# A change to a kernel

A Trainium2 kernel in raw Bass. Each change is traced through the code before it is run; then its result is given, and at the end why.

## The inputs

From the reference program:

~~~python
kernel_name = 'mk_decoder_preln_d2_seqx_r8_0bd736'
~~~

The reference program's inputs, by name, type and shape:

~~~text
x: float32 [16, 256, 128]
ctx_512: float32 [16, 64, 64]
L0_attn_in_proj_w: float32 [512, 128]
L0_attn_conv_w: float32 [256, 1, 4]
L0_attn_conv_b: float32 [256]
L0_attn_x_proj_w: float32 [40, 256]
L0_attn_dt_proj_w: float32 [256, 8]
L0_attn_dt_proj_b: float32 [256]
L0_attn_A_log: float32 [256, 16]
L0_attn_D: float32 [256]
L0_attn_out_proj_w: float32 [128, 256]
L0_attn_gate_w: float32 [8, 128]
L0_attn_w1: float32 [8, 512, 128]
L0_attn_w2: float32 [8, 128, 512]
L0_xattn_Wk: float32 [128, 128]
L0_xattn_bk: float32 [128]
L0_xattn_Wq: float32 [128, 128]
L0_xattn_bq: float32 [128]
L0_xattn_Wv: float32 [128, 128]
L0_xattn_bv: float32 [128]
L0_xattn_Wck: float32 [64, 128]
L0_xattn_bck: float32 [128]
L0_xattn_Wcq: float32 [128, 128]
L0_xattn_bcq: float32 [128]
L0_xattn_Wcv: float32 [64, 128]
L0_xattn_bcv: float32 [128]
L0_xattn_Wp: float32 [128, 128]
L0_xattn_bp: float32 [128]
L0_ffn_clip_x: float32 [1]
L0_ffn_clip_down: float32 [1]
L0_ffn_w_gate: float32 [352, 128]
L0_ffn_w_up: float32 [352, 128]
L0_ffn_w_down: float32 [128, 352]
L1_attn_w_in: float32 [128, 128]
L1_attn_w_out: float32 [128, 128]
L1_attn_w_gate: float32 [128, 128]
L1_attn_b_gate: float32 [128]
L1_attn_log_decay: float32 [64]
L1_attn_frequency: float32 [64]
L1_attn_coupling: float32 [4, 16, 16]
L1_attn_w_mlp1: float32 [512, 128]
L1_attn_b_mlp1: float32 [512]
L1_attn_w_mlp2: float32 [128, 512]
L1_attn_b_mlp2: float32 [128]
L1_attn_ln1_g: float32 [128]
L1_attn_ln1_b: float32 [128]
L1_attn_ln2_g: float32 [128]
L1_attn_ln2_b: float32 [128]
L1_xattn_ln1_g: float32 [128]
L1_xattn_ln1_b: float32 [128]
L1_xattn_ln2_g: float32 [128]
L1_xattn_ln2_b: float32 [128]
L1_xattn_a1_wq: float32 [16, 128, 32]
L1_xattn_a1_wk: float32 [16, 128, 32]
L1_xattn_a1_wv: float32 [16, 128, 32]
L1_xattn_a1_li1_w: float32 [512, 128]
L1_xattn_a1_li1_b: float32 [128]
L1_xattn_a1_lnx_g: float32 [128]
L1_xattn_a1_lnx_b: float32 [128]
L1_xattn_a1_lny_g: float32 [128]
L1_xattn_a1_lny_b: float32 [128]
L1_xattn_a1_ln3_g: float32 [128]
L1_xattn_a1_ln3_b: float32 [128]
L1_xattn_a1_li2_w: float32 [128, 512]
L1_xattn_a1_li2_b: float32 [512]
L1_xattn_a1_li3_w: float32 [512, 128]
L1_xattn_a1_li3_b: float32 [128]
L1_xattn_a2_wq: float32 [16, 128, 32]
L1_xattn_a2_wk: float32 [16, 64, 32]
L1_xattn_a2_wv: float32 [16, 64, 32]
L1_xattn_a2_li1_w: float32 [512, 128]
L1_xattn_a2_li1_b: float32 [128]
L1_xattn_a2_lnx_g: float32 [128]
L1_xattn_a2_lnx_b: float32 [128]
L1_xattn_a2_lny_g: float32 [64]
L1_xattn_a2_lny_b: float32 [64]
L1_xattn_a2_ln3_g: float32 [128]
L1_xattn_a2_ln3_b: float32 [128]
L1_xattn_a2_li2_w: float32 [128, 512]
L1_xattn_a2_li2_b: float32 [512]
L1_xattn_a2_li3_w: float32 [512, 128]
L1_xattn_a2_li3_b: float32 [128]
L1_ffn_Wr: float32 [8, 128]
L1_ffn_W1: float32 [8, 512, 128]
L1_ffn_W2: float32 [8, 128, 256]
~~~

## The kernel

This version passes the check below. Parts that the changes do not touch are left out, as marked.

~~~python
import itertools
import math
from contextlib import ExitStack
import concourse.bass as bass
from concourse import mybir
F32 = mybir.dt.float32
BF16 = mybir.dt.bfloat16
I32 = mybir.dt.int32
U32 = mybir.dt.uint32
ACT = mybir.ActivationFunctionType
ALU = mybir.AluOpType
AX_X = mybir.AxisListType.X
P = 128
NB, L = 16, 256
NT = NB * L // P
TB = L // P
C = 128
EPS = 1e-5
# ... lines 19 to 21 left out
def wait(eng, sem, value):
    if isinstance(value, int) and value <= 0:
        return
    eng.wait_ge(sem, value)
def turns(eng, n, first=1, last=0):
    for t in range(min(first, n)):
        yield t
    if n - last > first:
        with eng.Fori(first, n - last) as t:
            yield t
    for t in range(max(first, n - last), n):
        yield t
class Steps:
    def __init__(self, eng, sem):
        self.eng, self.sem = eng, sem
        self.base, self.n = 0, 0
        self.turn, self.per_turn, self.origin, self.peeled = None, None, None, 0
    def begin(self, turn):
        if isinstance(turn, int):
            if self.origin is None:
                self.base += self.n
            else:
                assert self.n == self.per_turn or self.n == 0, (self.n, self.per_turn)
                self.base = self.origin + turn * self.per_turn if not isinstance(self.turn, int) else self.base + self.n
            self.peeled = turn + 1
        else:
            if self.origin is None:
                self.per_turn = self.n
                self.base += self.n
                self.origin = self.base - self.peeled * self.per_turn
            assert self.n == self.per_turn, (self.n, self.per_turn)
            self.base = self.origin + turn * self.per_turn
        self.turn, self.n = turn, 0
    def done(self, ins):
        self.n += 1
        ins.then_inc(self.sem, 1)
    def sync(self):
        self.eng.wait_ge(self.sem, self.base + self.n)
    def do(self, ins):
        self.done(ins)
        self.sync()
    def hold(self, cell):
        self.sync()
        self.done(self.eng.tensor_tensor(cell[:, 1:2], cell[:, 0:1], cell[:, 0:1], ALU.add))
# ... lines 66 to 73 left out
    def sb(self, name, shape, dt=F32):
        return self.ctx.enter_context(self.nc.sbuf_tensor(self.prefix + name, shape, dt))
    def ps(self, name, shape, dt=F32):
# ... lines 77 to 84 left out
class Norm:
    def __init__(self, sc, tag, tiles):
        self.tiles = tiles
        self.stat = sc.sb(tag + "stat", [P, tiles, 8])
        self.rstd = sc.sb(tag + "rstd", [P, tiles, 1])
        self.power = sc.sb(tag + "power", [P, tiles, 1])
        self.var = sc.sb(tag + "var", [P, tiles, 1])
        self.cell = sc.sb(tag + "cell", [P, 2])
        self.var_ready = sc.sem(tag + "var_ready")
        self.rstd_ready = sc.sem(tag + "rstd_ready")
        self.power_ready = sc.sem(tag + "power_ready")
    def setup(self, pool):
        pool.memset(self.power[:], -0.5).then_inc(self.power_ready, 1)
        pool.memset(self.cell[:], 0.0).then_inc(self.power_ready, 1)
        pool.wait_ge(self.power_ready, 2)
    def root(self, nc, pool, turn):
        pool.wait_ge(self.var_ready, turn + 1)
        nc.gpsimd.tensor_tensor(self.rstd[:], self.var[:], self.power[:], ALU.pow).then_inc(self.rstd_ready, 1)
    def rows(self, nc, ve, st, turn, src, dst):
        self.stats(nc, ve, st, turn, src)
        self.scaled(nc, ve, st, turn, src, dst)
    def stats(self, nc, ve, st, turn, src):
        if isinstance(turn, int) and turn == 0:
            ve.wait_ge(self.power_ready, 2)
        st.hold(self.cell)
        for t in range(self.tiles):
            st.done(nc.vector.bn_stats(self.stat[:, t, 0:6], src(t)))
        st.hold(self.cell)
        for t in range(self.tiles):
            st.done(nc.vector.bn_aggr(self.stat[:, t, 6:8], self.stat[:, t, 0:6]))
        st.sync()
        nc.vector.tensor_scalar(self.var[:], self.stat[:, :, 7:8], EPS, None, ALU.add).then_inc(self.var_ready, 1)
    def scaled(self, nc, ve, st, turn, src, dst):
        ve.wait_ge(self.rstd_ready, turn + 1)
        for t in range(self.tiles):
            st.done(nc.vector.tensor_scalar(dst(t), src(t), self.stat[:, t, 6:7], self.rstd[:, t, 0:1],
                                            ALU.subtract, ALU.mult))
# ... lines 122 to 127 left out
    eng.affine_select(out=ident, in_=ident, compare_op=ALU.not_equal, fill=1.0, base=0,
                      pattern=[[-1, ident.shape[-1]]], channel_multiplier=1).then_inc(sem, 1)
# ... lines 130 to 153 left out
    def __init__(self, sc, ring=NT):
# ... lines 155 to 163 left out
        for k, row in enumerate((self.first[:, i, :], self.second[:, i % self.ring, :])):
            nc.gpsimd.indirect_dma_start(xs, bass.IndirectOffsetOnAxis(self.idx[:, k, i:i + 1], 0), row, None).then_inc(self.sent, 16)
def mamba(nc, xres, rt, ident, dram, mtag, store):
    NS, GN = 16, 4
    NG = NS // GN
    TAPS = 4
# ... lines 170 to 177 left out
    with ExitStack() as ctx:
        sc = Scope(nc, ctx, "s1_")
# ... lines 180 to 192 left out
        norm = Norm(sc, "n_", TB)
        stat = sc.sb("stat", [P, NT, 8])
        var = sc.sb("var", [P, NT, 1])
        nmean = sc.sb("nmean", [P, NT])
        dd = sc.sb("dd", [P, 2, P])
        cell = sc.sb("cell", [P, 2])
        h = sc.sb("h", [P, TB, C])
        xn = [sc.sb(f"xn{s}", [P, TB, C]) for s in range(2)]
        shift = sc.sb("shift", [P, TB])
# ... lines 202 to 207 left out
        bc = sc.sb("bc", [32, L])
# ... lines 209 to 229 left out
        before = sc.sb("before", [P, P])
# ... lines 231 to 233 left out
        both = sc.sb("both", [P, T, E])
# ... lines 235 to 243 left out
        rest, seek = (spent[:, T * E * k:T * E * (k + 1)].rearrange("p (t e) -> p t e", e=E) for k in range(2))
# ... lines 245 to 259 left out
        turnP, outP = resP[:, 0, :], endsP[:, 1, :].rearrange("p (g c) -> p g c", g=TB)
# ... lines 261 to 267 left out
        S = {n: sc.sem(n) for n in names}
        block = ctx.enter_context(nc.Block())
        def rows(buf, t):
            return buf[:, TB * t:TB * t + TB, :] if isinstance(t, int) else buf[:, bass.ds(t * TB, TB), :]
        def cols(buf, t):
            return buf[:, TB * t:TB * t + TB] if isinstance(t, int) else buf[:, bass.ds(t * TB, TB)]
        def row(buf, t, g):
            i = t * TB + g
            return buf[:, i, :] if isinstance(i, int) else buf[:, bass.ds(i, 1), :]
# ... lines 277 to 287 left out
        def _(sp):
            pairs = [(conv[:, k, :], dram["s1_conv"][k:k + 1, :].to_broadcast([P, 256])) for k in range(TAPS)]
# ... lines 290 to 296 left out
        def _(pool):
# ... lines 298 to 305 left out
            def front(t):
# ... lines 307 to 310 left out
                rstd = norm.rstd[:, :, 0]
                nc.gpsimd.tensor_tensor(shift[:], cols(nmean, t), rstd, ALU.mult).then_inc(S["shifts"], 1)
# ... lines 313 to 396 left out
        def _(ac):
            def norm_in(t):
                ac.wait_ge(S["shifts"], t + 1)
                wait(ac, S["grown"], t)
                for g in range(TB):
                    ins = nc.scalar.activation(h[:, g, :], row2(xres, t, g), ACT.Identity, bias=shift[:, g:g + 1],
                                               scale=norm.rstd[:, g, :])
# ... lines 404 to 432 left out
            def shares(lump):
                mine = first12[:, lump * T:lump * T + T, :]
# ... lines 435 to 441 left out
            def turn_in(t):
                ac.wait_ge(S["turned"], t + 1)
                wait(ac, S["projected"], 2 * t)
                nc.scalar.activation(xnT[:, TAPS - 1:], turnP, ACT.Copy).then_inc(S["xnT_ready"], 1)
# ... lines 446 to 688 left out
        def _(ve):
# ... lines 690 to 700 left out
                nc.vector.tensor_scalar(var[:, lo:hi], stat[:, lo:hi, 7:8], EPS, None, ALU.add).then_inc(S["means"], 1)
                nc.vector.tensor_scalar(nmean[:, lo:hi], stat[:, lo:hi, 6], -1.0, None, ALU.mult).then_inc(S["means"], 1)
# ... lines 703 to 713 left out
            nc.vector.tensor_scalar(aneg[:], aneg[:], -1.0, None, ALU.mult).then_inc(S["setup"], 1)
# ... lines 715 to 746 left out
            def choose(lump):
# ... lines 748 to 751 left out
                mine = lgs[:, lump * T:lump * T + T, :]
# ... lines 753 to 818 left out
def mlp(nc, xres, ident, dram, tag, src, dst):
    G = 4
    N = NT // G
    W = G * P
    H = 4
    with ExitStack() as ctx:
        sc = Scope(nc, ctx, tag)
# ... lines 826 to 830 left out
        norm = Norm(sc, "n_", G)
        xn = [sc.sb(f"xn{s}", [P, G, C]) for s in range(2)]
# ... lines 833 to 835 left out
        turnP = sc.ps("turnP", [P, W])
        outP = [sc.ps(f"outP{s}", [P, G, C]) for s in range(2)]
        hidP = [sc.ps(f"hidP{s}", [P, W]) for s in range(4)]
        names = ("front_loaded", "loaded", "step", "tail_step", "xn_ready", "turned", "xT_ready", "hidden", "acted", "out", "out_used")
        S = {n: sc.sem(n) for n in names}
        block = ctx.enter_context(nc.Block())
        def row(buf, t, g):
            i = t * G + g
            return buf[:, i, :] if isinstance(i, int) else buf[:, bass.ds(i, 1), :]
        def rows(buf, t):
            return buf[:, G * t:G * t + G, :] if isinstance(t, int) else buf[:, bass.ds(t * G, G), :]
# ... lines 847 to 865 left out
        def _(ac):
            def turn_in(t, s):
                ac.wait_ge(S["turned"], t + 1)
                wait(ac, S["hidden"], (t - 1) * H)
                nc.scalar.activation(xT[s][:], turnP[:], ACT.Identity, scale=ln[:, 0:1], bias=ln[:, 1:2]
                                     ).then_inc(S["xT_ready"], 1)
# ... lines 872 to 874 left out
            for t, s in groups(ac):
# ... lines 876 to 878 left out
                for c in range(H):
                    ac.wait_ge(S["hidden"], t * H + c + 1)
                    nc.scalar.activation(act[s][:, c, :], hidP[c][:], ACT.Gelu, bias=b1[:, c:c + 1]).then_inc(S["acted"], 1)
        @block.tensor
        def _(pe):
            pe.wait_ge(S["front_loaded"], 32)
            def turn(t, s):
                pe.wait_ge(S["xn_ready"], t + 1)
                wait(pe, S["xT_ready"], t)
                for g in range(G):
                    ins = nc.tensor.transpose(turnP[:, g * P:(g + 1) * P], xn[s][:, g, :], ident[:])
                ins.then_inc(S["turned"], 1)
            def hid(t, s):
# ... lines 892 to 895 left out
            def out(t, s):
                wait(pe, S["out_used"], t - 1)
# ... lines 898 to 913 left out
        def _(ve):
            st = Steps(ve, S["step"])
            def front(t, s):
                wait(ve, S["turned"], t - 1)
                norm.rows(nc, ve, st, t, lambda g: row(src, t, g), lambda g: xn[s][:, g, :])
                st.sync()
                nc.vector.tensor_copy(seen[:], xn[s][:, 0, 0:1]).then_inc(S["xn_ready"], 1)
            def carry(t):
                mine = rows(dst, t)
                st.do(nc.vector.tensor_tensor(mine, mine, rows(src, t), ALU.add))
                st.done(nc.vector.tensor_tensor(mine, mine, b2[:].unsqueeze(1).to_broadcast([P, G, C]), ALU.add))
            def take(t, s):
                ve.wait_ge(S["out"], t + 1)
                st.sync()
                nc.vector.tensor_tensor(rows(dst, t), rows(dst, t), outP[s][:], ALU.add).then_inc(S["out_used"], 1)
# ... lines 929 to 942 left out
def mlp_route(nc, xres, ident, dram, tag, mtag, src, rt, store):
    G = 4
    N = NT // G
    W = G * P
# ... lines 947 to 953 left out
    with ExitStack() as ctx:
        sc = Scope(nc, ctx, tag)
# ... lines 956 to 961 left out
        norm = Norm(sc, "n_", G)
        rnorm = Norm(sc, "r_", G)
        xn = [sc.sb(f"xn{s}", [P, G, C]) for s in range(2)]
# ... lines 965 to 970 left out
        before = sc.sb("before", [P, P])
# ... lines 972 to 974 left out
        rest = sc.sb("rest", [P, G, E])
        seek = sc.sb("seek", [P, G, E])
        hot = sc.sb("hot", [P, 2, G, E])
        both = sc.sb("both", [P, G, E])
# ... lines 979 to 992 left out
        turnP = sc.ps("turnP", [P, W])
        outP = [sc.ps(f"outP{s}", [P, G, C]) for s in range(2)]
# ... lines 995 to 998 left out
        S = {n: sc.sem(n) for n in names}
        block = ctx.enter_context(nc.Block())
        def rows(buf, t):
            return buf[:, G * t:G * t + G, :]
# ... lines 1003 to 1010 left out
        def _(pool):
# ... lines 1012 to 1017 left out
            for k, row in enumerate((first, second)):
                pool.iota(row[:, :, C], pattern=[[1, NT]], base=CAP * k, channel_multiplier=NT, **exact).then_inc(S["consts"], 1)
# ... lines 1020 to 1042 left out
        def _(ac):
            def turn_in(t):
                ac.wait_ge(S["turned"], t + 1)
                wait(ac, S["hidden"], (t - 1) * H)
                nc.scalar.activation(xT[t % 2][:], turnP[:], ACT.Identity, scale=ln[:, 0:1], bias=ln[:, 1:2]
                                     ).then_inc(S["xT_ready"], 1)
# ... lines 1049 to 1051 left out
            for t in range(N + 4):
                if t < N:
                    wait(ac, S["out"], t - 1)
                    for c in range(H):
                        ac.wait_ge(S["hidden"], t * H + c + 1)
                        nc.scalar.activation(act[t % 2][:, c, :], hidP[c][:], ACT.Gelu, bias=b1[:, c:c + 1]).then_inc(S["acted"], 1)
# ... lines 1058 to 1073 left out
        def _(pe):
            pe.wait_ge(S["front_loaded"], 32)
            def turn(t):
                pe.wait_ge(S["xn_ready"], t + 1)
                wait(pe, S["xT_ready"], t)
                for g in range(G):
                    ins = nc.tensor.transpose(turnP[:, g * P:(g + 1) * P], xn[t % 2][:, g, :], ident[:])
                ins.then_inc(S["turned"], 1)
            def hid(t):
# ... lines 1083 to 1086 left out
            def out(t):
                wait(pe, S["out_used"], t - 1)
# ... lines 1089 to 1133 left out
        def _(ve):
# ... lines 1135 to 1138 left out
            def front(t):
                norm.scaled(nc, ve, st, t, lambda g: tile(src, t, g), lambda g: xn[t % 2][:, g, :])
                st.sync()
                nc.vector.tensor_copy(seen[:], xn[t % 2][:, 0, 0:1]).then_inc(S["xn_ready"], 1)
            def carry(t):
                mine = rows(xres, t)
                st.do(nc.vector.tensor_tensor(mine, mine, rows(src, t), ALU.add))
                st.done(nc.vector.tensor_tensor(mine, mine, b2[:].unsqueeze(1).to_broadcast([P, G, C]), ALU.add))
            def take(t):
                ve.wait_ge(S["out"], t + 1)
                st.sync()
                nc.vector.tensor_tensor(rows(xres, t), rows(xres, t), outP[t % 2][:], ALU.add).then_inc(S["out_used"], 1)
            def choose(r):
# ... lines 1152 to 1164 left out
                nc.vector.tensor_tensor(both[:], hot[:, 0], hot[:, 1], ALU.add).then_inc(S["chosen"], 1)
# ... lines 1166 to 1181 left out
            for t in range(N + 4):
# ... lines 1183 to 1188 left out
                if of(t, 1):
                    ve.wait_ge(S["out_used"], t)
# ... lines 1191 to 1197 left out
                if t + 2 < N:
                    ve.wait_ge(S["turned"], t + 1)
# ... lines 1200 to 1218 left out
class Prepare:
# ... lines 1220 to 1222 left out
        self.norm = Norm(sc, "n_", TB)
# ... lines 1224 to 1228 left out
    def row(self, buf, b, g):
        i = b * TB + g
        return buf[:, i, :] if isinstance(i, int) else buf[:, bass.ds(i, 1), :]
    def rows(self, buf, b):
        return buf[:, TB * b:TB * b + TB, :] if isinstance(b, int) else buf[:, bass.ds(b * TB, TB), :]
# ... lines 1234 to 1236 left out
    def step(self, ve, st, b, k):
        nc, last = self.nc, k == self.norms
        if k > 0:
# ... lines 1240 to 1242 left out
            if self.affine and k == self.norms - 1:
                wide = lambda i: self.gain[:, i, :].unsqueeze(1).to_broadcast([P, TB, C])
                mine = self.rows(self.dst, b)
# ... lines 1246 to 1253 left out
        else:
            st.sync()
            nc.vector.tensor_copy(self.seen[:], self.norm.rstd[:, 0, :]).then_inc(self.hat_ready, 1)
def attend_self(nc, ident, dram, tag, hat, base, dst, kind, D, ln, bias, src, affine=None, twice=False):
# ... lines 1258 to 1268 left out
    with ExitStack() as ctx:
        sc = Scope(nc, ctx, tag)
# ... lines 1271 to 1281 left out
        ident16 = sc.sb("ident16", [P, P], BF16)
# ... lines 1283 to 1285 left out
        cell = sc.sb("cell", [P, 2])
        xqT = sc.sb("xqT", [P, L])
# ... lines 1288 to 1308 left out
        S = {n: sc.sem(n) for n in names}
# ... lines 1310 to 1313 left out
        def rows(buf, t):
            return buf[:, TB * t:TB * t + TB, :] if isinstance(t, int) else buf[:, bass.ds(t * TB, TB), :]
# ... lines 1316 to 1402 left out
        def _(ac):
            ac.wait_ge(S["loaded"], LOADED)
            if kind == "causal":
                nc.scalar.activation(ident16[:], ident[:], ACT.Copy).then_inc(S["ident16_ready"], 1)
            if bias:
                nc.scalar.activation(bqs[:], bq[:], ACT.Copy, scale=SCALE).then_inc(S["bias_ready"], 1)
# ... lines 1409 to 1452 left out
            def exps(t, s, p):
                i = p % 2
                n = t * PAIRS + p
                wait(ac, S["turned"], n - 1)
# ... lines 1457 to 1486 left out
        def _(pe):
# ... lines 1488 to 1552 left out
            def turn(t, s, p):
                i = p % 2
                pe.wait_ge(S["exped"], t * PAIRS + p + 1)
                wait(pe, S["probT_ready"], t * PAIRS + p)
                for h in range(2):
                    for m, a in enumerate(BLOCKS):
                        ins = nc.tensor.transpose(probP[:, h, m * P:m * P + P], prob[i][:, h, a:a + P], ident[:])
                ins.then_inc(S["turned"], 1)
            def pv(t, s, quad):
# ... lines 1562 to 1570 left out
                for x in range(2):
                    kt = SHARED if x == 0 else 1 - SHARED
                    a, b = (0, L) if x == 0 else lone
                    for j in range(4):
                        at_v = (4 * quad + j) * 32
                        mine = probT[(2 * quad + j // 2) % 4]
# ... lines 1577 to 1608 left out
        def _(ve):
# ... lines 1610 to 1625 left out
            def turn_out(t, s, p):
                i = p % 4
                ve.wait_ge(S["turned"], t * PAIRS + p + 1)
# ... lines 1629 to 1682 left out
def attend_cross(nc, ident, dram, tag, hat, base, dst, D, ln, bias, ctx_ln, affine=None, add_to=None):
# ... lines 1684 to 1692 left out
    with ExitStack() as ctx:
        sc = Scope(nc, ctx, tag)
# ... lines 1695 to 1706 left out
        cell = sc.sb("cell", [P, 2])
        xqT = sc.sb("xqT", [P, L])
# ... lines 1709 to 1737 left out
        S = {n: sc.sem(n) for n in names}
# ... lines 1739 to 1742 left out
        def rows(buf, t):
            return buf[:, TB * t:TB * t + TB, :] if isinstance(t, int) else buf[:, bass.ds(t * TB, TB), :]
# ... lines 1745 to 1779 left out
        def _(pool):
# ... lines 1781 to 1799 left out
            def stage_in(t, s):
# ... lines 1801 to 1807 left out
                nc.gpsimd.tensor_copy(y[s][:], src.unsqueeze(1).to_broadcast([KEYS, 2, KEYS])).then_inc(S["y_ready"], 1)
# ... lines 1809 to 1856 left out
        def _(ac):
            ac.wait_ge(S["loaded"], LOADED)
            if bias:
                nc.scalar.activation(bqs[:], bq[:], ACT.Copy, scale=SCALE).then_inc(S["bias_ready"], 1)
# ... lines 1861 to 1900 left out
            def exps(t, s, u):
                i = u % 2
                n = t * U + u
                wait(ac, S["turned"], n - 1)
# ... lines 1905 to 1907 left out
            def turn_out(t, s, u):
                i = u % 2
                ac.wait_ge(S["turned"], t * U + u + 1)
# ... lines 1911 to 1937 left out
        def _(pe):
# ... lines 1939 to 1946 left out
            def make(n, b, s):
# ... lines 1948 to 1960 left out
                elif n == "K":
                    pe.wait_ge(S["y_ready"], b + 1)
                    for c in range(OT):
                        ins = nc.tensor.matmul(itemB[:, c * KEYS:c * KEYS + KEYS], wk[:, c, :], y[s][:, 0, :], start=True, stop=True)
                elif n == "V":
                    pe.wait_ge(S["y_ready"], b + 1)
# ... lines 1967 to 1990 left out
            def turn(t, s, u):
                i = u % 2
                pe.wait_ge(S["exped"], t * U + u + 1)
                wait(pe, S["probT_ready"], t * U + u - 1)
                for jp in range(2):
                    for r in range(TB):
                        ins = nc.tensor.transpose(probP[i][:, jp, r * P:r * P + P], prob[i][:, r * L + jp * P:r * L + jp * P + P], ident[:])
                ins.then_inc(S["turned"], 1)
# ... lines 1999 to 2031 left out
        def _(ve):
# ... lines 2033 to 2044 left out
            def maxes(t, s, u):
# ... lines 2046 to 2049 left out
                nc.vector.tensor_reduce(nmax[:, i, :], groups(scoreP[i][:]), AX_X, ALU.max).then_inc(S["maxed"], 1)
# ... lines 2051 to 2054 left out
            def sums(t, s, u):
# ... lines 2056 to 2059 left out
                nc.vector.tensor_reduce(den[s][:, :, 4 * u:4 * u + 4], prob[i][:].rearrange("p (r j k) -> p r j k", r=2, k=KEYS),
                                        AX_X, ALU.add).then_inc(S["densed"], 1)
# ... lines 2062 to 2065 left out
            def take(n, b, s):
# ... lines 2067 to 2069 left out
                if n == "L":
                    nc.vector.tensor_tensor(rows(dst, b), rows(base, b), itemA[:, 0:TB * P].rearrange("p (g c) -> p g c", g=TB),
                                            ALU.add).then_inc(used["L"], 1)
                    if not bias:
# ... lines 2074 to 2088 left out
            for t, s in batches(ve):
                st.begin(t)
# ... lines 2091 to 2105 left out
            wait(ve, S["biased"], 0 if bias else NB)
def heads32(w, np):
    out = np.zeros((w.shape[0], 16, 32), w.dtype)
    out[:, :, 0:8] = w.reshape(w.shape[0], 16, 8)
    return out.reshape(w.shape[0], 4, P)
# ... lines 2111 to 2127 left out
        attend_cross(nc, ident, dram, "s2c_", hat, xres, xres, 8, False, True, False)
def layout3(i, np):
    return {"s3_wg": i["L0_ffn_w_gate"], "s3_wu": i["L0_ffn_w_up"], "s3_wd": i["L0_ffn_w_down"],
            "s3_clip": np.concatenate([i["L0_ffn_clip_x"], i["L0_ffn_clip_down"]]).reshape(1, 2)}
def stage3(nc, xres, ident, dram):
    I = 352
    MC = [P, P, I - 2 * P]
# ... lines 2135 to 2140 stand in the diff
    with ExitStack() as ctx:
        sc = Scope(nc, ctx, "s3_")
        wgu = sc.sb("wgu", [P, 2, NC, C])
        wd = sc.sb("wd", [P, I])
        clip = sc.sb("clip", [P, 2])
        sig = sc.sb("sig", [P, 2])
        wmax = sc.sb("wmax", [P, 2 * NC + 1])
        wscale = sc.sb("wscale", [P, 2 * NC + 1])
        winv = sc.sb("winv", [P, 2 * NC + 1])
        wguq = sc.sb("wguq", [P, 2, NC, C], BF16)
        wdq = sc.sb("wdq", [P, I], BF16)
        wguT = sc.sb("wguT", [P, 2, NC, P], BF16)
        wdT = sc.sb("wdT", [P, NC, C], BF16)
        ident16 = sc.sb("ident16", [P, P], BF16)
# ... lines 2155 to 2164 stand in the diff
        inv = sc.sb("inv", [P, 2])
        guscale = sc.sb("guscale", [P, 2 * NC])
        hid = sc.sb("hid", [P, NC, NT * P])
        silu = sc.sb("silu", [P, NC, W])
        hmaxs = sc.sb("hmaxs", [P, N * NC])
        hmax = sc.sb("hmax", [P, 1])
        hall = sc.sb("hall", [P, 1])
        hq = [sc.sb(f"hq{s}", [P, NC, W], BF16) for s in range(2)]
        y = sc.sb("y", [P, W])
        gateP = sc.ps("gateP", [P, NC, W])
        upP = sc.ps("upP", [P, NC, W])
        turnP = [sc.ps(f"turnP{s}", [P, 2 * W], BF16) for s in range(2)]
# ... lines 2177 to 2197 stand in the diff
            sp.wait_ge(S["filled"], 2)
            cut = lambda w: w[0:2 * P, :].rearrange("(c p) h -> p c h", p=P)
            load_all(sp, S["loaded"],
                     [(wgu[:, 0, 0:2, :], cut(dram["s3_wg"])), (wgu[:, 1, 0:2, :], cut(dram["s3_wu"])),
                      (wgu[0:MC[2], 0, 2, :], dram["s3_wg"][2 * P:I, :]),
                      (wgu[0:MC[2], 1, 2, :], dram["s3_wu"][2 * P:I, :]),
                      (wd[:], dram["s3_wd"]), (clip[:], dram["s3_clip"].to_broadcast([P, 2]))])
        @block.gpsimd
# ... lines 2206 to 2214 stand in the diff
            nc.gpsimd.partition_all_reduce(hall[:], hmax[:], P, bass.bass_isa.ReduceOp.max).then_inc(S["hall_ready"], 1)
# ... lines 2216 to 2221 stand in the diff
            nc.scalar.activation(wguT[:].rearrange("p a c f -> p (a c f)"), turnP[0][:, 0:2 * NC * P], ACT.Copy
                                 ).then_inc(S["wT"], 1)
            ac.wait_ge(S["w_turned"], 2)
            for c in range(NC):
                ins = nc.scalar.activation(wdT[0:MC[c], c, :], turnP[1][0:MC[c], c * P:(c + 1) * P], ACT.Copy)
# ... lines 2227 to 2241 stand in the diff
            pe.wait_ge(S["w_q"], 1)
            for a in range(2):
                for c in range(NC):
                    ins = nc.tensor.transpose(turnP[0][:, (a * NC + c) * P:(a * NC + c + 1) * P], wguq[:, a, c, :], ident16[:])
            ins.then_inc(S["w_turned"], 1)
            for c, m in enumerate(MC):
                ins = nc.tensor.transpose(turnP[1][0:m, c * P:(c + 1) * P], wdq[:, c * P:c * P + m], ident16[:])
            ins.then_inc(S["w_turned"], 1)
# ... lines 2250 to 2264 stand in the diff
                                     ).then_inc(S["gate"], 1)
# ... lines 2266 to 2272 stand in the diff
                    for c, m in enumerate(MC):
                        ins = nc.tensor.matmul(outP[s][:, g * C:(g + 1) * C], hq[s][0:m, c, g * P:(g + 1) * P], wdT[0:m, c, :],
                                               start=(c == 0), stop=(c == NC - 1))
                ins.then_inc(S["out"], 1)
        @block.vector
# ... lines 2278 to 2284 stand in the diff
                                            apply_absolute_value=True))
            st.do(nc.vector.tensor_reduce(wmax[:, 2 * NC:], wd[:], AX_X, ALU.max, apply_absolute_value=True))
            st.do(nc.vector.tensor_scalar(wscale[:], wmax[:], 1.0 / QMAX, None, ALU.mult))
            st.do(nc.vector.reciprocal(winv[:], wscale[:]))
            for a in range(2):
                for c in range(NC):
                    st.done(nc.vector.tensor_scalar(wgu[:, a, c, :], wgu[:, a, c, :], winv[:, a * NC + c:a * NC + c + 1], QMAX,
                                                    ALU.mult, ALU.min))
            st.done(nc.vector.tensor_scalar(wd[:], wd[:], winv[:, 2 * NC:], QMAX, ALU.mult, ALU.min))
            st.sync()
            for b in (wgu, wd):
                st.done(nc.vector.tensor_scalar(b[:], b[:], -QMAX - 1.0, ROUND, ALU.max, ALU.add))
            st.sync()
            st.done(nc.vector.tensor_scalar(wguq[:], wgu[:], -ROUND, None, ALU.add))
# ... lines 2299 to 2311 stand in the diff
            ve.wait_ge(S["xall_ready"], 1)
# ... lines 2313 to 2360 stand in the diff
            "s4_bg": np.tile(g("b_gate").reshape(1, 1, C), (1, 4, 1)), "s4_ld": g("log_decay").reshape(64, 1), "s4_fr": g("frequency").reshape(64, 1),
            "s4_cpl": g("coupling"), "s4_w1": g("w_mlp1").T.reshape(C, 4, P), "s4_b1": g("b_mlp1").reshape(4, P).T,
            "s4_w2": g("w_mlp2").T.reshape(4, P, C).transpose(1, 0, 2), "s4_b2": g("b_mlp2").reshape(1, C),
            "s4_ln": np.stack([g("ln1_g"), g("ln1_b"), g("ln2_g"), g("ln2_b")], axis=1)}
def stage4(nc, xres, ident, dram):
    K = 64
    G = 4
    N = NT // G
    W = G * P
# ... lines 2370 to 2374 left out
    ROUND = 1.5 * 2.0 ** 23
# ... lines 2376 to 2378 left out
    with ExitStack() as ctx:
        sc = Scope(nc, ctx, "s4_")
# ... lines 2381 to 2396 left out
        power = sc.sb("power", [K, K])
# ... lines 2398 to 2400 left out
        turn = sc.sb("turn", [K, 2, K])
# ... lines 2402 to 2406 left out
        cell = sc.sb("cell", [P, 2])
        seen = sc.sb("seen", [P, 1])
        stat = [sc.sb(f"stat{s}", [P, G, 8]) for s in range(2)]
        var = [sc.sb(f"var{s}", [P, G]) for s in range(2)]
# ... lines 2411 to 2416 left out
        xn = [sc.sb(f"xn{s}", [P, G, C]) for s in range(2)]
# ... lines 2418 to 2425 left out
        turnP = sc.ps("turnP", [P, W])
        hP = sc.ps("hP", [P, W])
        outP = sc.ps("outP", [P, W])
# ... lines 2429 to 2431 left out
        turns_to, betas_to, gates_to = (turnP, hidP[0]), (outP, moreP), (hP, hidP[1])
        hid_to = (hidP[0], hidP[1], moreP)
        names = ("ln_loaded", "front_loaded", "wave_loaded", "loaded", "blocks", "zeroed", "consts", "ones_ready", "powers", "mag_ready",
                 "magp_ready", "ang_ready", "trig_ready", "table_ready", "table_out", "mats_ready", "hand_ready", "weff_mm",
                 "weff_ready", "step", "back_step", "pool_step", "var_ready", "rs_ready", "xn_ready", "turned", "xT_ready",
                 "beta_mm", "beta_ready", "gate_mm", "gate_ready", "states", "states_out", "staged", "cturned", "cT_ready", "h_mm",
                 "x1_ready", "var2_ready", "rstd2_ready", "n2_ready", "n2_turned", "x2T_ready", "hidden", "acted", "out", "out_used")
        S = {n: sc.sem(n) for n in names}
        scratch = nc.dram_tensor("s4_scratch", (3, K, 2 * K), F32, kind="Internal").ap()
        block = ctx.enter_context(nc.Block())
        def rows(buf, t):
            return buf[:, G * t:G * t + G, :]
# ... lines 2444 to 2465 left out
        def _(pool):
# ... lines 2467 to 2469 left out
            pool.memset(eps[:], EPS).then_inc(S["consts"], 1)
            pool.memset(cell[:], 0.0).then_inc(S["consts"], 1)
# ... lines 2472 to 2478 left out
            def roots(t):
                s = t % 2
                pool.wait_ge(S["var_ready"], t + 1)
                wait(pool, S["xn_ready"], t - 1)
# ... lines 2483 to 2489 left out
            def powers(part):
                pool.wait_ge(S["mag_ready"], 1)
                cols = slice(16 * part, 16 * part + 16)
# ... lines 2493 to 2510 left out
            for t in range(N):
# ... lines 2512 to 2514 left out
                nc.gpsimd.tensor_tensor(ra[0][:], var[0][:], half[:], ALU.pow).then_inc(S["rstd2_ready"], 1)
        @block.scalar
        def _(ac):
# ... lines 2518 to 2522 left out
            def turn_in(t):
                ac.wait_ge(S["turned"], t + 1)
                wait(ac, S["gate_mm"], t - 1)
                nc.scalar.activation(xT[t % 2][:], turns_to[t % 2][:], ACT.Identity, scale=ln[:, 0:1], bias=ln[:, 1:2]
                                     ).then_inc(S["xT_ready"], 1)
# ... lines 2528 to 2537 left out
            nc.scalar.activation(weff[:], turnP[0:K, 0:2 * C].rearrange("k (a c) -> k a c", a=2), ACT.Copy).then_inc(S["weff_ready"], 1)
# ... lines 2539 to 2568 left out
        def _(pe):
# ... lines 2570 to 2572 left out
            def turn(t):
                pe.wait_ge(S["xn_ready"], t + 1)
                wait(pe, S["xT_ready"], t - 1)
                for g in range(G):
                    ins = nc.tensor.transpose(turns_to[t % 2][:, g * P:(g + 1) * P], xn[t % 2][:, g, :], ident[:])
                ins.then_inc(S["turned"], 1)
# ... lines 2579 to 2638 left out
            def out(t):
                pe.wait_ge(S["acted"], t * H + H)
                wait(pe, S["out_used"], t)
# ... lines 2642 to 2669 left out
        def _(ve):
# ... lines 2671 to 2674 left out
            def stats(step, s, src, done):
# ... lines 2676 to 2682 left out
                nc.vector.tensor_scalar(var[s][:], stat[s][:, :, 7], EPS, None, ALU.add).then_inc(done, 1)
            def scaled(t):
                s = t % 2
                ve.wait_ge(S["rs_ready"], t + 1)
                wait(ve, S["turned"], t - 1)
# ... lines 2688 to 2691 left out
                nc.vector.tensor_copy(seen[:], xn[s][:, 0, 0:1]).then_inc(S["xn_ready"], 1)
# ... lines 2693 to 2730 left out
            rest = Steps(ve, S["back_step"])
# ... lines 2732 to 2734 left out
            ve.wait_ge(S["turned"], N)
            st.sync()
            def front(t):
                mine = rows(xres, t)
# ... lines 2739 to 2745 left out
            def scaled2(t):
# ... lines 2747 to 2752 left out
                nc.vector.tensor_copy(seen[:], xn[s][:, 0, 0:1]).then_inc(S["n2_ready"], 1)
            def take(t):
                ve.wait_ge(S["out"], t + 1)
                rest.sync()
                nc.vector.tensor_tensor(rows(xres, t), rows(xres, t), tiled(outP), ALU.add).then_inc(S["out_used"], 1)
# ... lines 2758 to 2792 left out
def sparse(nc, xres, ident, dram, tag, glu, store, src=None, rt=None, final=None):
    G = 4
    N = NT // G
    E = 8
    HK = 2 if glu else 4
    D = C + 2
    BIG = 3.0e38
    R = 2
    W = R * P
# ... lines 2802 to 2804 left out
    with ExitStack() as ctx:
        sc = Scope(nc, ctx, tag)
# ... lines 2807 to 2809 left out
        norm = Norm(sc, "n_", G) if src is None and rt is None else None
        row = None if rt else sc.sb("row", [P, 2, NT, D])
        if not rt:
            xnT = [sc.sb(f"xnT{s}", [P, G * P]) for s in range(2)]
            col = sc.sb("col", [P, NT, E])
            before = sc.sb("before", [P, P])
# ... lines 2816 to 2821 left out
            rest = sc.sb("rest", [P, NT, E])
            seek = sc.sb("seek", [P, NT, E])
            hot = [sc.sb(f"hot{k}", [P, NT, E]) for k in range(2)]
            both = sc.sb("both", [P, NT, E])
# ... lines 2826 to 2852 left out
        turnP = [sc.ps(f"turnP{s}", [P, G * P]) for s in range(2)]
# ... lines 2854 to 2859 left out
        S = {n: sc.sem(n) for n in names}
# ... lines 2861 to 2864 left out
        def rows(buf, t, g):
            i = t * G + g
            return buf[:, i, :] if isinstance(i, int) else buf[:, bass.ds(i, 1), :]
# ... lines 2868 to 2877 left out
        def _(sp):
# ... lines 2879 to 2892 left out
            for j, s, q, first, last in tiles(sp):
                wait(sp, S["scaled"], j - B + 1)
                r = sp.value_load(entry(map_row, j), min_val=0, max_val=E * CAP + E * W - W)
                sp.dma_start(xin[s][:], xs[bass.ds(r, W), :].rearrange("(p r) c -> p r c", p=P)).then_inc(came[s], 16)
# ... lines 2897 to 2956 left out
        def _(ve):
# ... lines 2958 to 2966 left out
            def route():
# ... lines 2968 to 2984 left out
                nc.vector.tensor_tensor(both[:], hot[0][:], hot[1][:], ALU.add).then_inc(S["chosen"], 1)
# ... lines 2986 to 3003 left out
                nc.vector.tensor_copy(row[:, 0, :, C + 1], share[:, :, 0]).then_inc(S["shares"], 1)
# ... lines 3005 to 3021 left out
            def turn_in(j, s, q):
                ve.wait_ge(S["xT_turned"], j + 1)
                wait(ve, S["hidden"], j - 1)
                nc.vector.tensor_copy(xT[s % 2][:], turnP[s % 2][:, 0:W]).then_inc(S["xT_ready"], 1)
# ... lines 3026 to 3031 left out
            def scale(j, s, q):
# ... lines 3033 to 3070 left out
        def _(ac):
            for j in turns(ac, 0 if rt else N // 2):
                for s in range(2):
                    t = j * 2 + s
                    ac.wait_ge(S["turned"], t + 1)
                    wait(ac, S["logits"], t - 1)
                    nc.scalar.activation(xnT[s][:], turnP[s][:], ACT.Copy).then_inc(S["xnT_ready"], 1)
# ... lines 3078 to 3091 left out
        def route(pe):
            pe.wait_ge(S["weights"], 16)
            for t in range(N):
# ... lines 3095 to 3099 left out
                ins.then_inc(S["turned"], 1)
# ... lines 3101 to 3108 left out
            nc.tensor.matmul(gateP[:, 1], ones[:], both[:], start=True, stop=True).then_inc(S["ranked"], 1)
        @block.tensor
        def _(pe):
            if not rt:
                route(pe)
            def turn(j, s, q):
                pe.wait_ge(came[s], 48 * q + 48)
                wait(pe, S["xT_ready"], j - 1)
                for i in range(R):
                    ins = nc.tensor.transpose(turnP[s % 2][:, i * P:i * P + P], xin[s][:, i, 0:C], ident[:])
                ins.then_inc(S["xT_turned"], 1)
            def hid(j, s):
# ... lines 3121 to 3145 left out
        sc = Scope(nc, ctx, "s5_")
# ... lines 3147 to 3178 left out
        sc = Scope(nc, ctx, "")
        xres = sc.sb("xres", [P, NT, C])
# ... lines 3181 to 3219 left out
~~~

## The check

Each version is built for the chip and then run in the instruction-level simulator with its race detector on. The run must end, and the outputs must be finite and agree with the reference within bounds. A version can fail by a data race, a semaphore race, a deadlock, NaN or inf, wrong values, a read of memory that it has not written, or a refusal by the build. The simulator fills memory that was never written with NaN and refuses most reads of bytes that still belong to an earlier tile.

## Change 1, to the kernel above

~~~diff
--- before.py
+++ after.py
@@ -2135,6 +2135,8 @@
     NC = len(MC)
     G = 4
     N = NT // G
+    Q = 8
+    NQ = NT // Q
     W = G * P
     QMAX = 127.0
     ROUND = 1.5 * 2.0 ** 23
@@ -2155,10 +2157,17 @@
         ones = sc.sb("ones", [P, P])
         diag = sc.sb("diag", [P, P])
         wdrow = sc.sb("wdrow", [P, C])
-        norm = Norm(sc, "n_", G)
+        stat = sc.sb("stat", [P, NT, 8])
+        var = sc.sb("var", [P, NT])
+        nmean = sc.sb("nmean", [P, NT])
+        power = sc.sb("power", [P, Q])
+        rstd = sc.sb("rstd", [P, NT])
+        shift = sc.sb("shift", [P, NT])
+        cell = sc.sb("cell", [P, 2])
         xn = sc.sb("xn", [P, NT, C])
-        xq = sc.sb("xq", [P, 2 * G, C], BF16)
+        xq = sc.sb("xq", [P, NT, C], BF16)
         xqT = sc.sb("xqT", [P, NT * P], BF16)
+        xmaxs = sc.sb("xmaxs", [P, NQ])
         xmax = sc.sb("xmax", [P, 1])
         xall = sc.sb("xall", [P, 1])
         scale = sc.sb("scale", [P, 2])
@@ -2177,21 +2186,13 @@
         outP = [gateP[:, s, :] for s in range(2)]
         names = ("loaded", "filled", "flat", "step", "w_q", "w_turned", "wT", "sig_ready", "xmax_ready", "xall_ready",
                  "xq_ready", "turned", "xqT_ready", "diag_ready", "wdrow_turned", "wdrow_ready", "gate", "up", "silu_ready",
-                 "hid_ready", "hmax_ready", "hall_ready", "hq_ready", "out", "out_used", "id16", "y_ready")
+                 "hid_ready", "hmax_ready", "hall_ready", "hq_ready", "out", "out_used", "id16", "flattened", "means", "rstd_ready", "shifts", "xn_ready", "quant", "y_ready", "x_ready")
         S = {n: sc.sem(n) for n in names}
         block = ctx.enter_context(nc.Block())
-        def pairs(eng):
-            for j in turns(eng, N // 2):
-                for s in range(2):
-                    yield 2 * j + s, s
         def rows(buf, t, n=G):
-            return buf[:, n * t:n * t + n, :] if isinstance(t, int) else buf[:, bass.ds(t * n, n), :]
-        def row(buf, t, g):
-            i = t * G + g
-            return buf[:, i, :] if isinstance(i, int) else buf[:, bass.ds(i, 1), :]
+            return buf[:, n * t:n * t + n, :]
         def cols(ap, t):
-            return ap[..., t * W:t * W + W] if isinstance(t, int) else ap[..., bass.ds(t * W, W)]
-        xqs = [xq[:, s * G:s * G + G, :] for s in range(2)]
+            return ap[..., t * W:t * W + W]
         LOADS = 6
         @block.sync
         def _(sp):
@@ -2206,9 +2207,16 @@
         def _(pool):
             pool.memset(wgu[:, :, 2, :], 1.0).then_inc(S["filled"], 1)
             pool.memset(ones[:], 1.0).then_inc(S["filled"], 1)
-            norm.setup(pool)
-            for t in turns(pool, N):
-                norm.root(nc, pool, t)
+            pool.memset(cell[:], 0.0).then_inc(S["flattened"], 1)
+            pool.memset(power[:], -0.5).then_inc(S["flattened"], 1)
+            pool.memset(hmaxs[:], 0.0).then_inc(S["flattened"], 1)
+            pool.wait_ge(S["flattened"], 3)
+            for q in range(NQ):
+                mine = slice(q * Q, q * Q + Q)
+                pool.wait_ge(S["means"], 2 * q + 2)
+                nc.gpsimd.tensor_tensor(rstd[:, mine], var[:, mine], power[:], ALU.pow).then_inc(S["rstd_ready"], 1)
+                pool.wait_ge(S["rstd_ready"], q + 1)
+                nc.gpsimd.tensor_tensor(shift[:, mine], nmean[:, mine], rstd[:, mine], ALU.mult).then_inc(S["shifts"], 1)
             pool.wait_ge(S["xmax_ready"], 1)
             nc.gpsimd.partition_all_reduce(xall[:], xmax[:], P, bass.bass_isa.ReduceOp.max).then_inc(S["xall_ready"], 1)
             pool.wait_ge(S["hmax_ready"], 1)
@@ -2216,6 +2224,12 @@
         @block.scalar
         def _(ac):
             nc.scalar.activation(ident16[:], ident[:], ACT.Copy).then_inc(S["id16"], 1)
+            for q in range(NQ):
+                ac.wait_ge(S["shifts"], q + 1)
+                for i in range(q * Q, q * Q + Q):
+                    ins = nc.scalar.activation(xn[:, i, :], xres[:, i, :], ACT.Identity, bias=shift[:, i:i + 1],
+                                               scale=rstd[:, i:i + 1])
+                ins.then_inc(S["xn_ready"], 1)
             ac.wait_ge(S["loaded"], 16 * LOADS)
             nc.scalar.activation(sig[:], clip[:], ACT.Sigmoid).then_inc(S["sig_ready"], 1)
             ac.wait_ge(S["w_turned"], 1)
@@ -2227,15 +2241,24 @@
             ins.then_inc(S["wT"], 1)
             ac.wait_ge(S["wdrow_turned"], 1)
             nc.scalar.activation(wdrow[:], upP[:, 0, 0:C], ACT.Copy).then_inc(S["wdrow_ready"], 1)
-            for t, s in pairs(ac):
+            def turn_in(t):
                 ac.wait_ge(S["turned"], t + 1)
-                nc.scalar.activation(cols(xqT[:], t), turnP[s][:, 0:W], ACT.Copy).then_inc(S["xqT_ready"], 1)
-            for t in turns(ac, N):
+                nc.scalar.activation(cols(xqT[:], t), turnP[t % 2][:, 0:W], ACT.Copy).then_inc(S["xqT_ready"], 1)
+            turn_in(0)
+            for t in range(N):
+                if t + 1 < N:
+                    turn_in(t + 1)
                 for c, m in enumerate(MC):
                     ac.wait_ge(S["gate"], t * NC + c + 1)
                     wait(ac, S["hid_ready"], (t - 1) * NC + c + 1)
                     nc.scalar.activation(silu[0:m, c, :], gateP[0:m, c, :], ACT.Silu, scale=guscale[0:m, c:c + 1]
                                          ).then_inc(S["silu_ready"], 1)
+            for t in range(N):
+                ac.wait_ge(S["quant"], t + 1)
+                wait(ac, S["out"], t - 1)
+                for c, m in enumerate(MC):
+                    ins = nc.scalar.activation(hq[t % 2][0:m, c, :], cols(hid[0:m, c, :], t), ACT.Copy, bias=-ROUND)
+                ins.then_inc(S["hq_ready"], 1)
         @block.tensor
         def _(pe):
             pe.wait_ge(S["id16"], 1)
@@ -2250,15 +2273,18 @@
             pe.wait_ge(S["diag_ready"], 1)
             nc.tensor.matmul(upP[:, 0, 0:C], ones[:], diag[:], start=True, stop=True).then_inc(S["wdrow_turned"], 1)
             pe.wait_ge(S["wT"], 2)
-            for t, s in pairs(pe):
+            def turn(t):
                 pe.wait_ge(S["xq_ready"], t + 1)
                 wait(pe, S["xqT_ready"], t - 1)
                 for g in range(G):
-                    ins = nc.tensor.transpose(turnP[s][:, g * P:(g + 1) * P], xqs[s][:, g, :], ident16[:])
+                    ins = nc.tensor.transpose(turnP[t % 2][:, g * P:(g + 1) * P], xq[:, t * G + g, :], ident16[:])
                 ins.then_inc(S["turned"], 1)
-            pe.wait_ge(S["xqT_ready"], N)
+            turn(0)
             pe.wait_ge(S["wdrow_ready"], 1)
-            for t in turns(pe, N):
+            for t in range(N):
+                if t + 1 < N:
+                    turn(t + 1)
+                pe.wait_ge(S["xqT_ready"], t + 1)
                 for c, m in enumerate(MC):
                     wait(pe, S["silu_ready"], (t - 1) * NC + c + 1)
                     nc.tensor.matmul(gateP[0:m, c, :], wguT[:, 0, c, 0:m], cols(xqT[:], t), start=True, stop=True
@@ -2266,7 +2292,8 @@
                     wait(pe, S["hid_ready"], (t - 1) * NC + c + 1)
                     nc.tensor.matmul(upP[0:m, c, :], wguT[:, 1, c, 0:m], cols(xqT[:], t), start=True, stop=True
                                      ).then_inc(S["up"], 1)
-            for t, s in pairs(pe):
+            for t in range(N):
+                s = t % 2
                 pe.wait_ge(S["hq_ready"], t + 1)
                 wait(pe, S["out_used"], t - 1)
                 for g in range(G):
@@ -2278,7 +2305,18 @@
         def _(ve):
             st = Steps(ve, S["step"])
             st.begin(0)
-            bc = lambda ap, shape: ap.to_broadcast(shape)
+            ve.wait_ge(S["flattened"], 3)
+            for q in range(NQ):
+                mine = slice(q * Q, q * Q + Q)
+                st.hold(cell)
+                for i in range(q * Q, q * Q + Q):
+                    st.done(nc.vector.bn_stats(stat[:, i, 0:6], xres[:, i, :]))
+                st.hold(cell)
+                for i in range(q * Q, q * Q + Q):
+                    st.done(nc.vector.bn_aggr(stat[:, i, 6:8], stat[:, i, 0:6]))
+                st.sync()
+                nc.vector.tensor_scalar(var[:, mine], stat[:, mine, 7], EPS, None, ALU.add).then_inc(S["means"], 1)
+                nc.vector.tensor_scalar(nmean[:, mine], stat[:, mine, 6], -1.0, None, ALU.mult).then_inc(S["means"], 1)
             ve.wait_ge(S["loaded"], 16 * LOADS)
             ve.wait_ge(S["filled"], 2)
             st.done(nc.vector.tensor_reduce(wmax[:, 0:2 * NC], wgu[:].rearrange("p a c h -> p (a c) h"), AX_X, ALU.max,
@@ -2299,13 +2337,12 @@
             nc.vector.tensor_scalar(wdq[:], wd[:], -ROUND, None, ALU.add).then_inc(S["w_q"], 1)
             st.sync()
             nc.vector.tensor_scalar(diag[:], ident[:], wscale[:, 2 * NC:], None, ALU.mult).then_inc(S["diag_ready"], 1)
-            for t in turns(ve, N):
-                st.begin(t)
-                norm.rows(nc, ve, st, t, lambda g: row(xres, t, g), lambda g: row(xn, t, g))
-            st.begin(N)
+            for q in range(NQ):
+                ve.wait_ge(S["xn_ready"], q + 1)
+                st.done(nc.vector.tensor_reduce(xmaxs[:, q:q + 1], rows(xn, q, Q), mybir.AxisListType.XY, ALU.max,
+                                                apply_absolute_value=True))
             st.sync()
-            nc.vector.tensor_reduce(xmax[:], xn[:], mybir.AxisListType.XY, ALU.max, apply_absolute_value=True
-                                    ).then_inc(S["xmax_ready"], 1)
+            nc.vector.tensor_reduce(xmax[:], xmaxs[:], AX_X, ALU.max).then_inc(S["xmax_ready"], 1)
             def scales(k, everywhere):
                 st.do(nc.vector.tensor_scalar(scale[:, k:k + 1], everywhere[:], sig[:, k:k + 1], 1.0 / QMAX, ALU.mult, ALU.mult))
                 st.do(nc.vector.reciprocal(inv[:, k:k + 1], scale[:, k:k + 1]))
@@ -2313,48 +2350,55 @@
             ve.wait_ge(S["sig_ready"], 1)
             scales(0, xall)
             st.do(nc.vector.tensor_scalar(guscale[:], wscale[:, 0:2 * NC], scale[:, 0:1], None, ALU.mult))
-            st.do(nc.vector.tensor_scalar(xn[:], xn[:], inv[:, 0:1], QMAX, ALU.mult, ALU.min))
-            st.do(nc.vector.tensor_scalar(xn[:], xn[:], -QMAX - 1.0, ROUND, ALU.max, ALU.add))
-            for t, s in pairs(ve):
-                wait(ve, S["turned"], t - 1)
-                nc.vector.tensor_scalar(xqs[s], rows(xn, t), -ROUND, None, ALU.add).then_inc(S["xq_ready"], 1)
-            for t in turns(ve, N):
+            for q in range(N // 2):
+                both = rows(xn, q, 2 * G)
+                st.do(nc.vector.tensor_scalar(both, both, inv[:, 0:1], QMAX, ALU.mult, ALU.min))
+                st.do(nc.vector.tensor_scalar(both, both, -QMAX - 1.0, ROUND, ALU.max, ALU.add))
+                for t in (2 * q, 2 * q + 1):
+                    nc.vector.tensor_scalar(rows(xq, t), rows(xn, t), -ROUND, None, ALU.add).then_inc(S["xq_ready"], 1)
+            def sizes(t):
+                ve.wait_ge(S["hid_ready"], t * NC + NC)
+                for c, m in enumerate(MC):
+                    st.done(nc.vector.tensor_reduce(hmaxs[0:m, t * NC + c:t * NC + c + 1], cols(hid[0:m, c, :], t), AX_X, ALU.max,
+                                                    apply_absolute_value=True))
+            for t in range(N):
                 for c, m in enumerate(MC):
                     ve.wait_ge(S["up"], t * NC + c + 1)
                     ve.wait_ge(S["silu_ready"], t * NC + c + 1)
                     nc.vector.scalar_tensor_tensor(out=cols(hid[0:m, c, :], t), in0=upP[0:m, c, :],
                                                    scalar=guscale[0:m, NC + c:NC + c + 1], in1=silu[0:m, c, :],
                                                    op0=ALU.mult, op1=ALU.mult).then_inc(S["hid_ready"], 1)
-            ve.wait_ge(S["hid_ready"], N * NC)
-            for c, m in enumerate(MC):
-                st.done(nc.vector.tensor_reduce(hmaxs[0:m, c:c + 1], hid[0:m, c, :], AX_X, ALU.max, apply_absolute_value=True))
-            st.done(nc.vector.memset(hmaxs[MC[2]:P, 2:3], 0.0))
+                if t:
+                    sizes(t - 1)
+            sizes(N - 1)
             st.sync()
-            nc.vector.tensor_reduce(hmax[:], hmaxs[:, 0:NC], AX_X, ALU.max).then_inc(S["hmax_ready"], 1)
+            nc.vector.tensor_reduce(hmax[:], hmaxs[:], AX_X, ALU.max).then_inc(S["hmax_ready"], 1)
             ve.wait_ge(S["hall_ready"], 1)
             scales(1, hall)
             ve.wait_ge(S["wdrow_ready"], 1)
             st.do(nc.vector.tensor_scalar(wdrow[:], wdrow[:], scale[:, 1:2], None, ALU.mult))
-            rest = Steps(ve, S["y_ready"])
-            for t, s in pairs(ve):
-                rest.begin(t)
+            def quant(t):
                 for c, m in enumerate(MC):
-                    rest.done(nc.vector.tensor_scalar(cols(hid[0:m, c, :], t), cols(hid[0:m, c, :], t), inv[0:m, 1:2], QMAX,
-                                                      ALU.mult, ALU.min))
-                rest.sync()
+                    st.done(nc.vector.tensor_scalar(cols(hid[0:m, c, :], t), cols(hid[0:m, c, :], t), inv[0:m, 1:2], QMAX,
+                                                    ALU.mult, ALU.min))
+                st.sync()
                 for c, m in enumerate(MC):
-                    rest.done(nc.vector.tensor_scalar(cols(hid[0:m, c, :], t), cols(hid[0:m, c, :], t), -QMAX - 1.0, ROUND,
-                                                      ALU.max, ALU.add))
-                rest.sync()
-                wait(ve, S["out"], t - 1)
-                for c, m in enumerate(MC):
-                    ins = nc.vector.tensor_scalar(hq[s][0:m, c, :], cols(hid[0:m, c, :], t), -ROUND, None, ALU.add)
-                ins.then_inc(S["hq_ready"], 1)
+                    ins = nc.vector.tensor_scalar(cols(hid[0:m, c, :], t), cols(hid[0:m, c, :], t), -QMAX - 1.0, ROUND,
+                                                  ALU.max, ALU.add)
+                ins.then_inc(S["quant"], 1)
+            def add(t):
                 ve.wait_ge(S["out"], t + 1)
-                nc.vector.tensor_tensor(y[:].rearrange("p (g c) -> p g c", g=G), outP[s].rearrange("p (g c) -> p g c", g=G),
+                wait(ve, S["x_ready"], t)
+                nc.vector.tensor_tensor(y[:].rearrange("p (g c) -> p g c", g=G), outP[t % 2].rearrange("p (g c) -> p g c", g=G),
                                         wdrow[:].unsqueeze(1).to_broadcast([P, G, C]), ALU.mult).then_inc(S["out_used"], 1)
                 ve.wait_ge(S["out_used"], t + 1)
-                rest.do(nc.vector.tensor_tensor(rows(xres, t), rows(xres, t), y[:].rearrange("p (g c) -> p g c", g=G), ALU.add))
+                nc.vector.tensor_tensor(rows(xres, t), rows(xres, t), y[:].rearrange("p (g c) -> p g c", g=G), ALU.add
+                                        ).then_inc(S["x_ready"], 1)
+            quant(0)
+            for t in range(N):
+                if t + 1 < N:
+                    quant(t + 1)
+                add(t)
 def layout4(i, np):
     g = lambda n: i["L1_attn_" + n]
     return {"s4_win": g("w_in").T, "s4_wout": g("w_out").T.reshape(2, 64, C).transpose(1, 0, 2), "s4_wg": g("w_gate").T,
~~~

### Trace

1. The diff, hunk by hunk.
- Constants: Q = 8, NQ = 32/8 = 4.
- Buffers: `norm` is replaced by `stat`, `var`, `nmean`, `power`, `rstd`, `shift` and `cell`. `xq` grows to [P, 32, 128] BF16 and `xmaxs` [P, 4] is new.
- Names: seven semaphores added. `pairs`, `row` and `xqs` go, and `rows`/`cols` become static.
- Pool: three memsets on `flattened`, then four `pow`/`mult` pairs.
- ACT: `xn` computed in four groups, `turn_in` interleaved with Silu, and a new loop writing `hq`.
- PE: `turn(t+1)` placed before the gate/up matmuls of t; the out loop is static.
- VE: statistics first, partial maxima, `xq` in pairs, `sizes`, `quant`, `add`.

2. Space. `xq` goes from 2 KiB to 32*128*2 = 8 KiB per partition, and `stat` takes 1 KiB. The large printed buffers are `hid` 48 KiB, `xn` 16, `xres` 16, `xqT` 8, `silu` 6 and `hq` 6. That is far from the limit. PSUM is unchanged: `gateP` 3 banks, `upP` 3, `turnP` 2. The 34 stage semaphores stay below the 45 or so of `stage4`.

3. Do removed names survive? `bc` was a lambda, and no remaining stage3 line calls it. `pairs` and `xqs` are replaced at every use. `norm` has no remaining reader. `y_ready` is created and never used, which is harmless.

4. Statistics. VE does `ve.wait_ge(S["flattened"], 3)`, and Pool posts exactly three, so `cell` and `hmaxs` are written first. For q=0, `hold` waits on step 0, issues its add, then come 8 `bn_stats`. The second `hold` waits for step 9, so `bn_aggr` reads finished `stat`. `st.sync()` waits for 18 before `var` and `nmean` read columns 7 and 6. For q=3 the slice is 24:32, ending at NT. Each `hold` syncs before rewriting `cell[:, 1:2]`.

5. Pool reads. `pool.wait_ge(S["means"], 2 * q + 2)` covers `var` and `nmean` of group q; the values are 2, 4, 6, 8, all from VE in queue order. `rstd` is written, then `pool.wait_ge(S["rstd_ready"], q + 1)` precedes the multiply that reads it. The Trainium skill warns that consecutive Pool instructions are no barrier; this wait supplies one. All operands are [P, 8] in SBUF, legal for Pool.

6. ACT `xn`. `ac.wait_ge(S["shifts"], q + 1)` implies both `shift` and `rstd`. Bias and scale are [P, 1] slices in SBUF, as `norm_in` in mamba uses them. x*rstd - mean*rstd equals the old formula up to rounding. Only the eighth activation increments. The Trainium skill describes ScalarE as a strict FIFO, and the `wdT` loop already signals on its last instruction. VE then waits `xn_ready` q+1 before each reduction into `xmaxs[:, q:q+1]`, and `st.sync()` precedes the final reduction.

7. Could the early order deadlock? VE waits on nothing from Pool beyond `flattened` before it posts all eight `means`. ACT performs `xn` before `w_turned`, and its inputs need only those `means`. VE posts `w_q` before it asks for `xn_ready`. SP still waits `filled` 2, which Pool posts first. PE takes `diag_ready` and `wT` 2, then `turn(0)`. No cycle appears.

8. Quantising x. For each of four q, two `st.do` calls rewrite eight rows, then t = 2q and 2q+1 write separate slices of `xq`. Counts run 1 to 8. `xq` is full size, so dropping the `turned` wait exposes no slot. The values are ROUND plus an integer, and the subtraction is exact into bf16.

9. `turnP` reuse. `turn(t)` waits `xqT_ready` >= t-1. t=2 waits 1, meaning `turn_in(0)` has read bank `turnP[0]`; t=7 waits 6, meaning `turn_in(5)` has read `turnP[1]`. For t=0 and 1, the weight contents were read before `wT` reached 2, which PE awaited. No bank is shared concurrently.

10. Interleaved gate loop. PE runs turn(0), turn(1), gate/up(0), turn(2), gate/up(1). ACT runs turn_in(0), turn_in(1), Silu(0), turn_in(2), Silu(1). Turn_in(2) needs `turned` 3, behind up(0), which at t=0 has no `hid_ready` wait. In the middle, turn(4) sits behind up(2,2), which needs `hid_ready` 6, i.e. VE hid(1,2). That needs Silu(1,2), which ACT issues before turn_in(3). ACT reaches turn_in(4) after Silu(2), which needs only gate(2) and hid(1). At t=7 no turn follows. No cycle.

11. Bank reuse there. Gate(t,c) waits for Silu(t-1,c), up(t,c) waits for hid(t-1,c), and Silu(t,c) waits for hid(t-1,c). `pe.wait_ge(S["xqT_ready"], t + 1)` guards each rhs. `upP[:, 0]` for the weight row was read before `wdrow_ready`. `guscale` was finished by `st.do` before any `xq_ready`.

12. Is any part of `hmaxs` unwritten or stale? It has N*NC = 24 columns, and `sizes(t)` writes 3t to 3t+2. For c=2 only partitions 0:96 are written; the others hold Pool's zero, ordered by `flattened`. `sizes(t-1)` waits `hid_ready` 3t, already issued on VE; `sizes(7)` waits 24. `st.sync()` precedes the full reduction.

13. `quant`. The first pass is counted and synced; the second posts `quant` on its third instruction. VE is strict FIFO, and the old `hq_ready` increment had the same form. ACT waits `quant` t+1 and reads `hid` columns that VE never rewrites.

14. Is `ACT.Copy, bias=-ROUND` legal and exact? The Trainium skill's ScalarE page says bias may be an immediate, that adding a constant runs there, and that func(scale*in+bias) is one fp32 fma. The result is an integer within -128..127, exact in BF16. The builder's treatment of a float bias with Copy is not printed; this is a small remaining risk.

15. `hq` and `outP`. ACT waits `out` >= t-1: t=2 waits 1, so out(0) has read `hq[0]`. PE waits `out_used` t-1: t=2 waits 1, so add(0) has read bank 0. The first out writes `gateP[:, 0]` after `hq_ready` 1, which follows every Silu through `hid_ready` 24.

16. `add`. `y` is written after `x_ready` >= t, so the previous reader has finished, and `out_used` t+1 is awaited before `y` is read. VE order is quant(0), quant(1), add(0), up to quant(7), add(6), add(7). ACT's `hq(t+1)` needs `out` t, and PE posts it without VE's add(t), so nothing loops back. ACT's reads of `xres` ended before `xn_ready` 4.

17. The last `xres` add posts `x_ready` 8 and nobody waits, where `rest.do` waited before. The next stage's reads then rest on the block's end. The lines of the block's exit are not printed, so this stays a residual doubt, not a finding.

18. No failing access was found. The riskiest new accesses are ACT's `hq` from `hid`, closed by `ac.wait_ge(S["quant"], t + 1)` with `wait(ac, S["out"], t - 1)`, and the last unwaited `xres` write. The forecast is a pass, with doubt left on the immediate bias and the block end.

Verdict before the run: it passes the check (chance of passing: 84 in 100).

### Result

The version passed the check. It also gave the right result on a Trainium2 chip.

## Why change 1 passed

A near version deadlocked:

~~~text
DeadlockException: Deadlock detected!
simulate(): machine quiescent with 20 timeline(s) still parked — deadlock:
  core 0 I-12346: parked on SemWait { wait: SyncWait { sync_type: semaphore, id: 124, ant_name: Some("s3_hmax_ready"), wait_mode: sem_ge_imm, wait_value: Some(1), wait_reg: None }, receive_overhead_ns: 35 }
  core 0 I-12410: parked on SemWait { wait: SyncWait { sync_type: semaphore, id: 123, ant_name: Some("s3_hid_ready"), wait_mode: sem_ge_imm, wait_value: Some(1), wait_reg: None }, receive_overhead_ns: 8 }
[cut]
~~~

From that version to this one:

~~~diff
--- before.py
+++ after.py
@@ -2166,5 +2166,5 @@
         cell = sc.sb("cell", [P, 2])
         xn = sc.sb("xn", [P, NT, C])
-        xq = sc.sb("xq", [P, 2 * G, C], BF16)
+        xq = sc.sb("xq", [P, NT, C], BF16)
         xqT = sc.sb("xqT", [P, NT * P], BF16)
         xmaxs = sc.sb("xmaxs", [P, NQ])
@@ -2194,5 +2194,4 @@
         def cols(ap, t):
             return ap[..., t * W:t * W + W]
-        xqs = [xq[:, s * G:s * G + G, :] for s in range(2)]
         LOADS = 6
         @block.sync
@@ -2279,5 +2278,5 @@
                 wait(pe, S["xqT_ready"], t - 1)
                 for g in range(G):
-                    ins = nc.tensor.transpose(turnP[t % 2][:, g * P:(g + 1) * P], xqs[t % 2][:, g, :], ident16[:])
+                    ins = nc.tensor.transpose(turnP[t % 2][:, g * P:(g + 1) * P], xq[:, t * G + g, :], ident16[:])
                 ins.then_inc(S["turned"], 1)
             turn(0)
@@ -2357,6 +2356,5 @@
                 st.do(nc.vector.tensor_scalar(both, both, -QMAX - 1.0, ROUND, ALU.max, ALU.add))
                 for t in (2 * q, 2 * q + 1):
-                    wait(ve, S["turned"], t - 1)
-                    nc.vector.tensor_scalar(xqs[t % 2], rows(xn, t), -ROUND, None, ALU.add).then_inc(S["xq_ready"], 1)
+                    nc.vector.tensor_scalar(rows(xq, t), rows(xn, t), -ROUND, None, ALU.add).then_inc(S["xq_ready"], 1)
             def sizes(t):
                 ve.wait_ge(S["hid_ready"], t * NC + NC)
~~~

The riskiest place is VE's `xq` loop. VE issues all eight `xq` writes before its first `hid` write, while PE now interleaves `turn(t + 1)` with the gate and up matmuls. VE must therefore get through that loop without needing a late turn.

The passing version ensures this with `xq` at `[P, NT, C]` and `nc.vector.tensor_scalar(rows(xq, t), ...)`. Every t has its own slice, so VE needs no `turned` wait.

The near version kept two slots and `wait(ve, S["turned"], t - 1)`. At t=5 VE wants `turned` 4, which is `turn(3)`. On PE that turn is issued after the matmuls of t=1. Their up matmul for c=0 waits for `hid_ready` 1, which only VE's first `hid` write posts, behind the blocked `xq` loop. That closes the cycle.

The message fits. One instruction is parked on `s3_hid_ready` at 1, likely PE's up matmul or ACT's Silu, both of t=1, c=0, since both ask for that value. Pool's wait on `s3_hmax_ready` at 1 is downstream. VE's own wait is not in the printed part.

The rule comes from the code: in-order streams whose waits form a circle never advance. Two-slot reuse of `xq` was safe in the kernel before the change, because PE finished all turns before any gate matmul.

The trace in hindsight. Step 10 decided it: it ran PE and ACT by hand (`turn(4)` behind up(2,2), `hid_ready` 6) and found no cycle. Step 8 noted that a full-size `xq` removes the `turned` wait, but only as slot safety. Neither step says that VE must reach its first `hid` write without waiting for PE's later turns, which is the point the near version breaks, so the real risk was closed only in part. Step 14 rested on a guess about the immediate bias with Copy; the build, the simulator and the chip run accepted it. Step 17 rested on left-out lines about the block's end; the simulator reported no race there, and the chip gave the right result in its run.

To carry over. When transposes are interleaved with matmuls that wait on a later VE phase, check that VE's earlier phase needs no transpose issued behind those matmuls: a two-slot buffer's reuse wait closes the cycle, a slice for every turn does not.
